# A change to a kernel

A Trainium2 kernel in raw Bass. Each change is traced through the code before it is run; then its result is given, and at the end why.

## The inputs

From the reference program:

~~~python
kernel_name = 'mk_sandwich_d1_jaxref_r8_37dac5'
~~~

The reference program's inputs, by name, type and shape:

~~~text
L0_attn_x: float32 [2, 1024, 128]
L0_attn_gamma_in: float32 [128]
L0_attn_Wq: float32 [128, 1024]
L0_attn_Wk: float32 [128, 1024]
L0_attn_Wv: float32 [128, 1024]
L0_attn_gnn_w: float32 [2, 64, 64]
L0_attn_gnn_b: float32 [2, 64]
L0_attn_lin_w: float32 [64, 64]
L0_attn_lin_b: float32 [64]
L0_attn_Wo: float32 [1024, 128]
L0_attn_gamma_out: float32 [128]
L0_ffn_wqkv: float32 [2, 128, 1536]
L0_ffn_q_scale: float32 [2, 64]
L0_ffn_k_scale: float32 [2, 64]
L0_ffn_wo: float32 [2, 512, 128]
L0_ffn_ln_g: float32 [2, 128]
L0_ffn_ln_b: float32 [2, 128]
L0_ffn_w1: float32 [2, 128, 682]
L0_ffn_b1: float32 [2, 682]
L0_ffn_w2: float32 [2, 341, 128]
L0_ffn_b2: float32 [2, 128]
~~~

## The kernel

This version passes the check below. Parts that the changes do not touch are left out, as marked.

~~~python
from contextlib import ExitStack
import numpy as np
import concourse.bass as bass
from concourse import mybir
F32 = mybir.dt.float32
F32R = mybir.dt.float32r
BF16 = mybir.dt.bfloat16
ACT = mybir.ActivationFunctionType
ALU = mybir.AluOpType
AX = mybir.AxisListType
P = 128
NB, NT, DM = 2, 1024, 128
NBLK = NT // P
HA, DH = 16, 64
HB = 8
INNER = HB * DH
HID = 341
# ... lines 18 to 20 left out
NH = NB * HA
NA = DEPTH * 16
NG = NA // 4
class Signal:
    def __init__(self, sem, events):
        self.sem = sem
        self.at = {key: i + 1 for i, key in enumerate(events)}
        self.n = 0
    def __getitem__(self, key):
        return self.sem, self.at.get(key, 0)
    def up(self, key):
        self.n += 1
        assert self.at[key] == self.n, (key, self.at[key], self.n)
        return self.sem
class Queue:
    def __init__(self, engine):
        self.e = engine
        self.met = {}
    def wait_ge(self, sem, value):
        if self.met.get(id(sem), 0) < value:
            self.met[id(sem)] = value
            self.e.wait_ge(sem, value)
class Steps:
    def __init__(self, sem):
        self.sem, self.n = sem, 0
    def up(self):
        self.n += 1
        return self.sem
    def now(self):
        return self.sem, self.n
def f32(ap):
    return ap.bitcast(F32)
def program(nc, I, OUT):
    with ExitStack() as ctx:
# ... lines 55 to 58 left out
        def sem(name):
            return ctx.enter_context(nc.semaphore(name))
        def signal(name, events):
            return Signal(sem(name), list(events))
# ... lines 63 to 65 left out
        def bank(k, n=1):
            return PS[:, k * 512:(k + n) * 512]
        x0 = sb(ctx, [P, 16, DM])
        identF = sb(ctx, [P, P])
        gam_in = sb(ctx, [P, 1])
        cm = sb(ctx, [P, 2, P])
        identR = sb(ctx, [P, P], F32R)
# ... lines 73 to 82 left out
        def sb1(shape, dt=F32):
            return sb(first, shape, dt)
        WqD = sb1([P, HA, DH])
        WkD = sb1([P, HA, DH])
        WV2 = sb1([P, HA, P])
        OF = [sb1([P, 8, P]) for _ in range(2)]
# ... lines 89 to 93 left out
        linb = sb1([DH, 1])
        gb = sb1([P, 2, DH])
# ... lines 96 to 115 stand in the diff
        Eh = sb1([P, EC], F32R)
        El = sb1([P, EC], F32R)
# ... lines 118 to 120 left out
        eD = [sb1([P, 8]) for _ in range(2)]
        RT = sb1([66, NT])
        RT2 = sb1([P, NT])
        gZ = [sb1([P, 4, 8]) for _ in range(2)]
# ... lines 125 to 144 left out
        KT = [tile(4 * (NT + DH)).rearrange("p (c n) -> p c n", c=4) for _ in range(NB)]
        QT = [tile(512).rearrange("p (c n) -> p c n", c=4) for _ in range(2)]
# ... lines 147 to 154 left out
        Z = [tile(8) for _ in range(2)]
# ... lines 156 to 177 left out
        NTL = len(tiles)
# ... lines 179 to 183 left out
        def due(k, o):
            q, r = divmod(k - 6, 4)
# ... lines 186 to 193 stand in the diff
        hops = [(t, k) for t in heads for k in (0, 2, 1, 3, 4, 5, 7, 9, 6, 8, 10, 11)]
        cores = [(a, j) for a in range(NA) for j in range(2)]
# ... lines 196 to 199 left out
        norms_ += [("mid", s, k) for k in (8, 10, 12, 14) for s in range(3)]
        norms_ += [("h", q) for q in range(5)] + [("h", 5), ("out", 4), ("h", 6), ("h", 7), ("out", 5), ("out", 6), ("out", 7)]
# ... lines 202 to 211 stand in the diff
        p_hop = signal("p_hop", hops)
        p_hopend = signal("p_hopend", halves)
        p_g2b = signal("p_g2b", heads)
        p_tT = signal("p_tT", halves)
        p_y = signal("p_y", halves)
# ... lines 217 to 225 stand in the diff
        a_ge1 = signal("a_ge1", halves)
        a_f2 = signal("a_f2", halves)
        a_g2 = signal("a_g2", halves)
        a_rt2 = signal("a_rt2", halves)
        a_ge2 = signal("a_ge2", heads)
        a_oft = signal("a_oft", halves)
# ... lines 232 to 238 stand in the diff
        d_nm = signal("d_nm", heads)
        d_ed = signal("d_ed", [(t, jb) for t in heads for jb in range(8)])
        d_el = signal("d_el", by_tile)
        d_ze = signal("d_ze", halves)
        d_deg = signal("d_deg", halves)
        d_pre = signal("d_pre", halves)
        d_o1 = signal("d_o1", halves)
        d_f2 = signal("d_f2", halves)
        d_gl = signal("d_gl", halves)
        d_p1 = signal("d_p1", heads)
        d_lin = signal("d_lin", ["LW", "LB", "ylin"])
        d_began = signal("d_began", range(2))
        d_y = signal("d_y", halves)
        d_var = signal("d_var", norms_)
        d_ln = signal("d_ln", norms_)
        d_res = signal("d_res", [("mid", k) for k in range(0, 16, 2)] + [("out", q) for q in range(4, 8)])
        w_half = signal("w_half", [0])
# ... lines 256 to 262 stand in the diff
        w_p2 = signal("w_p2", heads)
        fence = [Signal(sem("f_" + n), [0]) for n in ("pe", "dve", "act", "pool")]
# ... lines 265 to 303 left out
        w_tab = signal("w_tab", range(2))
        w_pw = signal("w_pw", blocks)
# ... lines 306 to 315 stand in the diff
        def x_ready(k0):
            return d_res["mid", k0 + 2]
# ... lines 318 to 335 left out
        def sync(e):
# ... lines 337 to 340 left out
            e.dma_start(identF[:], I["c_ident"]).then_inc(ld["id"], 16)
            e.dma_start(WqD[:], I["L0_attn_Wq"].rearrange("f (h d) -> f h d", h=HA)).then_inc(ld["wq"], 16)
            e.dma_start(WkD[:], I["L0_attn_Wk"].rearrange("f (h d) -> f h d", h=HA)).then_inc(ld["wk"], 16)
            e.dma_start(gam_in[:], I["L0_attn_gamma_in"].rearrange("(d a) -> d a", a=1)).then_inc(ld["gin"], 16)
            e.dma_start(Wv, I["L0_attn_Wv"]).then_inc(ld["wv"], 16)
            q.wait_ge(*d_zero["w0d"])
# ... lines 347 to 350 left out
            q.wait_ge(*d_zero["WG"])
# ... lines 352 to 359 left out
            for t in range(2):
                e.dma_start(gb[:, t, :], I["L0_attn_gnn_b"][t:t + 1, :].broadcast_to([P, DH])).then_inc(ld["gb"], 16)
# ... lines 362 to 367 stand in the diff
                e.dma_start(tab[:, f], I["c_rot"][f].rearrange("(k p) s d -> p k s d", p=P)).then_inc(ld["tab"], 16)
            for l in range(DEPTH):
                for s, name in enumerate(("L0_ffn_q_scale", "L0_ffn_k_scale")):
                    src = I[name][l:l + 1, :]
                    e.dma_start(qks[l][:, 0, s, :], src.broadcast_to([P, DH])).then_inc(ld[f"s{l}"], 16)
                    e.dma_start(qks[l][:, 1, s, 0:32], src[:, 32:64].broadcast_to([P, 32])).then_inc(ld[f"s{l}"], 16)
                    e.dma_start(qks[l][:, 1, s, 32:64], src[:, 0:32].broadcast_to([P, 32])).then_inc(ld[f"s{l}"], 16)
# ... lines 375 to 388 left out
                for f in range(2):
                    for c, n in CH:
                        src = I["L0_ffn_b1"][l, f * HID + c * P:f * HID + c * P + n].rearrange("(d a) -> d a", a=1)
                        e.dma_start(b1[l][0:n, 3 * f + c:3 * f + c + 1], src).then_inc(w, 16)
# ... lines 393 to 416 left out
        def tensor(e):
            q = Queue(e)
            def turn(g, b):
                q.wait_ge(ld["id"], 16)
# ... lines 421 to 426 left out
            def values():
                q.wait_ge(ld["wv"], 16)
                for g in range(2):
                    for r in range(4):
                        m = e.transpose(bank(4 + g)[:, r * P:(r + 1) * P], Wv[:, (4 * g + r) * P:(4 * g + r + 1) * P], identF[:])
                    m.then_inc(p_val.up(("T", g)), 1)
                q.wait_ge(*a_val["T", 1])
                q.wait_ge(ld["w0"], 32)
                for g in range(2):
# ... lines 436 to 438 left out
                    m.then_inc(p_val.up(("W", g)), 1)
            def linear(g, b):
# ... lines 441 to 444 left out
                elif g < 5:
# ... lines 446 to 449 left out
                    elif g > 1:
                        q.wait_ge(*a_lin[g - 2])
                    m = e.matmul(bank(b), LW[:], WO[0:DH, 4 * g - 4:4 * g, :], start=True, stop=True)
                else:
                    q.wait_ge(*d_vb[1, 1])
# ... lines 455 to 480 stand in the diff
                b, bk, w = t // HA, 6 + c, WR[t % RB]
                q.wait_ge(*d_turn[2 * b + c])
                q.wait_ge(*w_wr[t])
                if t == 0:
                    q.wait_ge(*a_val["W", c])
                elif t == 1:
                    q.wait_ge(*a_lin[3 - c])
                elif t == 2:
                    q.wait_ge(*d_o1[0, 1])
                else:
                    q.wait_ge(*d_y[t - 3, c])
                for k in range(4):
                    o = b * NT + (4 * c + k) * P
                    dst = bank(bk)[:, k * P:(k + 1) * P]
                    e.matmul(dst, xh[:, o:o + P], w[:, 0, :], start=True, stop=False)
                    e.matmul(dst, xh[:, o:o + P], w[:, 1, :], start=False, stop=False)
                    m = e.matmul(dst, xl[:, o:o + P], w[:, 0, :], start=False, stop=True)
                m.then_inc(p_pv.up((t, c)), 1)
            def smax(t, k):
                if t >= NH:
# ... lines 501 to 515 stand in the diff
                diag = c == ib // 4
                m = e.matmul(bank(b)[:, 0:hi - lo], Q1[r][:, ib * P:(ib + 1) * P], K1[r][:, lo:hi], start=True, stop=not diag)
# ... lines 518 to 552 stand in the diff
                m = e.matmul(b[:, 0:n], K2[r][:, jb * P:(jb + 1) * P], Q2[r][:, i0:i0 + n], start=False, stop=not diag)
                if diag:
                    m = e.matmul(b[:, 0:P], identB[:], cmB[:, 1, :], start=False, stop=True)
                m.then_inc(p_sc.up((t, k)), 1)
            def av(t, k):
                if t >= NH:
                    return
# ... lines 560 to 566 stand in the diff
                q.wait_ge(*d_vl[t, 1])
                dst = bank(4)[0:66, i0 - c * 512:512]
                e.matmul(dst, VH[r][:, jb, :], Eh[:, o:o + n], start=(jb == 0), stop=False)
                e.matmul(dst, VL[r][:, jb, :], Eh[:, o:o + n], start=False, stop=False)
                m = e.matmul(dst, VH[r][:, jb, :], El[:, o:o + n], start=False, stop=(jb == 4 * c + 3))
                if jb == 4 * c + 3:
                    m.then_inc(p_av.up((t, c)), 1)
            def graph1(t, c):
                if t >= NH:
                    return
                q.wait_ge(*a_rt[t, c])
# ... lines 578 to 591 left out
            def graph2(t, k):
                if not 0 <= t < NH:
                    return
# ... lines 595 to 601 stand in the diff
                e.matmul(dst, F2[:, jb, :], Eh[:, o:o + n], start=(jb == 0), stop=False)
                e.matmul(dst, F2[:, jb, :], El[:, o:o + n], start=False, stop=False).then_inc(p_hop.up((t, k)), 1)
                if jb == 4 * c + 3:
                    q.wait_ge(*d_gl[t, c])
                    for i in range(4):
                        m = e.matmul(bank(5)[:, i * P:(i + 1) * P], G2[:, 4 * c + i, :], identR[:], start=False, stop=(i == 3))
                    m.then_inc(p_hopend.up((t, c)), 1)
# ... lines 609 to 635 left out
                m.then_inc(p_y.up((t, c)), 1)
# ... lines 637 to 654 stand in the diff
                if t in (6, 7):
# ... lines 656 to 661 left out
                graph2(t - 1, 9)
# ... lines 663 to 708 left out
                av(t, 9)
# ... lines 710 to 727 stand in the diff
                graph2(t, 5)
                graph2(t, 7)
            q.wait_ge(*d_y[NH - 1, 1])
            e.transpose(bank(7)[:, 0:P], identF[:], identF[:]).then_inc(fence[0].up(0), 1)
# ... lines 732 to 756 left out
            def qkT(a, i):
# ... lines 758 to 761 left out
                src = qr[a % 2]
# ... lines 763 to 839 left out
            def gate(g, c, b=FB, free=None):
# ... lines 841 to 843 left out
                q.wait_ge(ld[f"w{l}_"], 192)
                e.matmul(bank(b)[0:n, :], w1[l][:, HID + c * P:HID + c * P + n], HF, start=True,
                         stop=True).then_inc(p_gate.up((g, c)), 1)
            def up(g, c, b=FB, free=None):
                l, n = g // 4, CH[c][1]
                q.wait_ge(*(free or fb_before(("up", g, c))))
                e.matmul(bank(b)[0:n, :], w1[l][:, c * P:c * P + n], HF, start=True, stop=True).then_inc(p_up.up((g, c)), 1)
# ... lines 851 to 912 left out
        def scalar(e):
            q = Queue(e)
            own = Steps(sem("s_act"))
            def turn(g):
# ... lines 917 to 919 left out
                e.activation(xh[:, g * 512:(g + 1) * 512], bank(b), ACT.Copy, scale=gam_in[:, 0:1]).then_inc(a_turn.up(g), 1)
            def values():
                for g in range(2):
                    q.wait_ge(*p_val["T", g])
                    e.copy(WvT[:, g * 512:(g + 1) * 512], bank(4 + g)).then_inc(a_val.up(("T", g)), 1)
                for g in range(2):
                    q.wait_ge(*p_val["W", g])
                    e.copy(WV2[:, 8 * g:8 * g + 8, DH:P], bank(6 + g).rearrange("p (h d) -> p h d", h=8)).then_inc(a_val.up(("W", g)), 1)
# ... lines 928 to 942 stand in the diff
                r = t % RB
                pv = bank(6 + c).rearrange("p (k d) -> p k d", k=4)
                ks = slice(4 * c, 4 * c + 4)
                q.wait_ge(*p_pv[t, c])
                q.wait_ge(*w_n2[t - RB, 1])
                q.wait_ge(*p_av[t - RB, 1])
# ... lines 949 to 959 stand in the diff
                c, jb, i0, n, o = tiles[k]
                b = bank(2 + k % 2)
                q.wait_ge(*p_sc[t, k])
                q.wait_ge(*(d_el[t, k - NS] if k >= NS else d_el[t - 1, k + NTL - NS]))
                q.wait_ge(*p_hop[t - 1, k])
                e.activation(Es[:, k % NS, 0:n], b[:, 0:n], ACT.Exp).then_inc(a_es.up((t, k)), 1)
                e.activation(Eh[:, o:o + n], b[:, 0:n], ACT.Exp).then_inc(a_eh.up((t, k)), 1)
            def av(t, c):
# ... lines 968 to 971 left out
                e.copy(RT[:, c * 512:(c + 1) * 512], bank(4)[0:66, :]).then_inc(a_rt.up((t, c)), 1)
            def feats(t, c):
# ... lines 974 to 981 left out
                e.copy(F2[:, ks, 0:DH], fF[u][:, ks, :]).then_inc(a_f2.up((t, c)), 1)
            def share(t, c):
# ... lines 984 to 988 left out
                e.copy(G2[:, ks, 0:DH], gf[:, ks, :]).then_inc(a_g2.up((t, c)), 1)
            def hopend(t, c):
# ... lines 991 to 994 left out
                e.copy(RT2[:, c * 512:(c + 1) * 512], bank(5)).then_inc(a_rt2.up((t, c)), 1)
# ... lines 996 to 1001 left out
            def tailT(t, c):
# ... lines 1003 to 1006 left out
                e.copy(OFT[:, c * 512:(c + 1) * 512], bank(6 + c)).then_inc(a_oft.up((t, c)), 1)
# ... lines 1008 to 1024 stand in the diff
                    turn(t - 4)
# ... lines 1026 to 1040 left out
                projv(t + 1, 0)
                av(t, 0)
                projv(t + 1, 1)
# ... lines 1044 to 1047 left out
                    linear(4, 6)
                scores(t, 9)
# ... lines 1050 to 1064 stand in the diff
            for f in fence:
                q.wait_ge(*f[0])
            def xT(g):
# ... lines 1068 to 1072 left out
                e.copy(HT[b][0:64, kb * P:kb * P + 512], bank(FB)[0:64, :])
                e.copy(HT[b][64:P, kb * P + 1:kb * P + 513], bank(FB)[64:P, :]).then_inc(a_xT.up(g), 1)
# ... lines 1075 to 1078 left out
            def values2(a):
# ... lines 1080 to 1084 left out
                e.copy(V[:, kb, :], bank(VB)).then_inc(a_vv.up(a), 1)
            def qkT(a, i):
# ... lines 1087 to 1091 left out
                dst = KT[b][:, :, DH + kb * P:DH + (kb + 1) * P] if i else QT[a % 2]
                e.copy(dst, bank(TB).rearrange("p (c n) -> p c n", c=4)).then_inc(a_qk.up((a, i)), 1)
            def exps(a):
# ... lines 1095 to 1097 left out
                for j in range(2):
# ... lines 1099 to 1101 left out
                    for c in range(4):
                        n = 4 * j + c
                        m = e.activation(E[u][:, n, :], bank(SB + j)[:, c * P:(c + 1) * P], ACT.Exp, bias=nmx[u][:, n:n + 1],
                                         scale=sc8[w][:, n:n + 1], accum_out=Z[u][:, n:n + 1])
# ... lines 1106 to 1114 left out
            def outT(a):
# ... lines 1116 to 1119 left out
                e.copy(OT, bank(OB)).then_inc(a_oT.up(a), 1)
            def shift(g, b=FB):
                q.wait_ge(*p_sh[g])
                q.wait_ge(*p_hT[g - 1])
                e.copy(H[:, :, 64:P], bank(b)[:, 0:256].rearrange("p (r d) -> p r d", r=4)).then_inc(a_sh.up(g), 1)
            def hT(g):
# ... lines 1126 to 1128 left out
                q.wait_ge(ld[f"w{l}_"], 192)
                e.activation(HF, bank(FB), ACT.Identity, bias=lnp[l][:, 1:2], scale=lnp[l][:, 0:1]).then_inc(a_hf.up(g), 1)
# ... lines 1131 to 1182 left out
        def gpsimd(e):
            q = Queue(e)
            own = Steps(sem("s_pool"))
# ... lines 1186 to 1188 left out
            def widen(t):
                if t >= NH:
# ... lines 1191 to 1202 stand in the diff
                q.wait_ge(*own.now())
                for i in range(2):
                    m = e.tensor_tensor(dst[1][i], src[i], dst[0][i].bitcast(F32), ALU.subtract)
                m.then_inc(w_wd.up(t), 1)
                q.wait_ge(ld["wv2"], 16)
                q.wait_ge(*a_val["W", 1])
                q.wait_ge(*p_pv[t - 2, 1])
# ... lines 1210 to 1222 stand in the diff
                ks = slice(4 * c, 4 * c + 4)
                q.wait_ge(*d_ze[t, c])
# ... lines 1225 to 1227 left out
                e.tensor_tensor(t1[:, ks, :], vW[t % RB][:, ks, :], gZ[t % 2][:, 1, ks].unsqueeze(2).broadcast_to([P, 4, DH]),
                                ALU.mult).then_inc(w_n2.up((t, c)), 1)
            def feats(t, c):
# ... lines 1231 to 1235 left out
                e.tensor_tensor(gf[:, ks, :], fF[u][:, ks, :], gZ[u][:, 1, ks].unsqueeze(2).broadcast_to([P, 4, DH]),
                                ALU.mult).then_inc(w_gf.up((t, c)), 1)
            def graph2b(t):
# ... lines 1239 to 1243 left out
                e.tensor_tensor(fF[u][:], fF[u][:], gb[:, 1:2, :].broadcast_to([P, 8, DH]), ALU.add).then_inc(w_fb.up(t), 1)
                q.wait_ge(*d_p1[t])
# ... lines 1246 to 1248 left out
            q.wait_ge(*w_half[0])
            power(("in", 0), 0, 4)
# ... lines 1251 to 1271 stand in the diff
                graph1(t, 1)
                widen(t + 3)
# ... lines 1274 to 1277 left out
            def part(l, f, s):
                q.wait_ge(ld["tab"], 32)
                q.wait_ge(ld[f"s{l}"], 96)
                m = e.tensor_tensor(tabl[l][:, f, :, s, :], tab[:, f, :, s, :], qks[l][:, f, s:s + 1, :].broadcast_to([P, 8, DH]), ALU.mult)
                if f and s:
                    m.then_inc(w_tab.up(l), 1)
# ... lines 1284 to 1316 left out
        def vector(e):
            q = Queue(e)
            own = Steps(sem("s_dve"))
            def ln_stats(key, src, a, z, twice=False):
                for k in range(a, z):
                    m = e.bn_stats(st6[:, k, :], src[:, k, :])
                m.then_inc(own.up(), 1)
                q.wait_ge(*own.now())
                for k in range(a, z):
                    m = e.bn_aggr(mv[:, k, :], st6[:, k, :])
                m.then_inc(own.up(), 1)
                q.wait_ge(*own.now())
                e.tensor_scalar(rs[:, a:z], mv[:, a:z, 1], 1.0 + EPS if twice else 1.0, EPS * EPS if twice else EPS,
                                ALU.mult, ALU.add).then_inc(d_var.up(key), 1)
# ... lines 1331 to 1339 left out
            def turn(g, b):
                sl = slice(g * 512, (g + 1) * 512)
                q.wait_ge(*a_turn[g])
                q.wait_ge(ld["gin"], 16)
                e.scalar_tensor_tensor(xl[:, sl], bank(b), gam_in[:, 0:1], f32(xh[:, sl]), ALU.mult,
                                       ALU.subtract).then_inc(d_turn.up(g), 1)
            def linear(g, b):
                q.wait_ge(*p_lin[g])
                if g == 0:
                    q.wait_ge(ld["lb"], 16)
                    q.wait_ge(*d_zero["lw"])
                    e.tensor_copy(LW[:, DH:P], bank(b)[0:DH, 0:DH]).then_inc(d_lin.up("LW"), 1)
                    e.tensor_copy(LBc[:], linb[:].broadcast_to([DH, P])).then_inc(d_lin.up("LB"), 1)
                else:
                    e.tensor_copy(ylin[:], bank(b)[:, 0:P]).then_inc(d_lin.up("ylin"), 1)
                    q.wait_ge(*d_lin["ylin"])
                    began(0)
# ... lines 1357 to 1375 stand in the diff
                r, ks = t % RB, slice(4 * c, 4 * c + 4)
                pv = bank(6 + c).rearrange("p (k d) -> p k d", k=4)
                q.wait_ge(*a_v[t, c])
                q.wait_ge(ld["gb"], 32)
                q.wait_ge(*d_pre[t - RB, 1])
                e.tensor_tensor(VL[r][:, ks, 0:DH], pv[:, :, 0:DH], f32(VH[r][:, ks, 0:DH]), ALU.subtract).then_inc(d_vl.up((t, c)), 1)
                e.tensor_tensor(vB[r][:, ks, :], pv[:, :, 0:DH], gb[:, 0:1, :].broadcast_to([P, 4, DH]), ALU.add).then_inc(d_vb.up((t, c)), 1)
            def smax(t, k):
                if t >= NH:
                    return
                ib, c = UNITS[k]
# ... lines 1387 to 1403 stand in the diff
                c, jb, i0, n, o = tiles[k]
                q.wait_ge(*a_es[t, k])
                if jb >= 4 * c:
                    q.wait_ge(*d_deg[t - 2, 1])
                    q.wait_ge(*(d_ed[t, jb - 1] if jb else d_ed[t - 1, 7]))
                    e.scalar_tensor_tensor(dscr[:], Es[:, k % NS, 0:P], 1.0, identF[:], ALU.mult, ALU.mult,
                                           accum_out=eD[t % 2][:, jb:jb + 1]).then_inc(d_ed.up((t, jb)), 1)
                q.wait_ge(*a_eh[t, k])
                e.tensor_tensor(El[:, o:o + n], Es[:, k % NS, 0:n], f32(Eh[:, o:o + n]), ALU.subtract).then_inc(d_el.up((t, k)), 1)
            def graph1(t, c):
# ... lines 1414 to 1426 left out
                q.wait_ge(*d_p1[t - 2])
                e.tensor_tensor(two(g[:, 1, ks]), z, ed, ALU.subtract).then_inc(d_ze.up((t, c)), 1)
                e.scalar_tensor_tensor(two(g[:, 3, ks]), z, 2.0, ed, ALU.mult, ALU.subtract).then_inc(own.up(), 1)
                deg = own.now()
                e.reciprocal(two(g[:, 2, ks]), z).then_inc(own.up(), 1)
# ... lines 1432 to 1435 left out
                e.tensor_tensor(four(t1[:, ks, :]), four(t1[:, ks, :]), pv[:, :, :, DH:P], ALU.add).then_inc(own.up(), 1)
                q.wait_ge(*own.now())
                q.wait_ge(*d_deg[t, c])
                e.tensor_tensor(t1[:, ks, :], t1[:, ks, :], g[:, 3, ks].unsqueeze(2).broadcast_to([P, 4, DH]),
                                ALU.mult).then_inc(own.up(), 1)
                q.wait_ge(*own.now())
# ... lines 1442 to 1445 left out
                e.tensor_tensor(four(OF[u][:, ks, 0:DH]), pv[:, :, :, 0:DH], four(g[:, 2, ks].unsqueeze(2).broadcast_to([P, 4, DH])),
                                ALU.mult).then_inc(d_o1.up((t, c)), 1)
            def feats(t, c):
# ... lines 1449 to 1452 left out
                e.tensor_tensor(F2[:, ks, DH:P], fF[t % 2][:, ks, :], f32(F2[:, ks, 0:DH]), ALU.subtract).then_inc(d_f2.up((t, c)), 1)
            def share(t, c):
# ... lines 1455 to 1459 left out
                e.tensor_tensor(G2[:, ks, DH:P], gf[:, ks, :], f32(G2[:, ks, 0:DH]), ALU.subtract).then_inc(d_gl.up((t, c)), 1)
            def graph2b(t):
# ... lines 1462 to 1465 left out
                e.tensor_tensor(t3[:], bank(5).rearrange("p (k d) -> p k d", k=8), gZ[t % 2][:, 3, :].unsqueeze(2).broadcast_to([P, 8, DH]),
                                ALU.mult).then_inc(d_p1.up(t), 1)
# ... lines 1468 to 1475 left out
            def onward(k0, s):
                key, z = ("mid", s, k0), k0 + 2
                if s == 0:
# ... lines 1479 to 1483 left out
                    e.tensor_tensor(Y[:, k0:z, :], Y[:, k0:z, :], gam_out[:].unsqueeze(1).broadcast_to([P, 2, DM]), ALU.mult).then_inc(own.up(), 1)
# ... lines 1485 to 1496 left out
            e.memset(w0d[:], 0.0).then_inc(d_zero.up("w0d"), 1)
            e.memset(WG[:], 0.0).then_inc(d_zero.up("WG"), 1)
            e.memset(ini[:, 0, :], 0.0)
            e.memset(ini[:, 1, :], 1.0).then_inc(own.up(), 1)
            q.wait_ge(*own.now())
# ... lines 1502 to 1509 stand in the diff
            turn(0, 0)
            turn(1, 1)
            q.wait_ge(ld["id"], 16)
            q.wait_ge(ld["cm"], 16)
# ... lines 1514 to 1529 stand in the diff
                if t in (6, 7):
# ... lines 1531 to 1567 left out
                scores(t, 11)
# ... lines 1569 to 1580 stand in the diff
                q.wait_ge(*f[0])
# ... lines 1582 to 1605 left out
            def norms(a):
# ... lines 1607 to 1613 left out
                e.tensor_tensor(kr, kr, ss[w][:, 8:16].unsqueeze(2).broadcast_to([P, 8, DH]), ALU.mult).then_inc(d_kn.up(a), 1)
                e.tensor_scalar(sc8[w].rearrange("p (j c) -> p c j", j=2), ss[w][:, 0:8].rearrange("p (c j) -> p c j", j=2),
                                8.0, None, ALU.mult).then_inc(d_sc8.up(a), 1)
            def softmax(a):
# ... lines 1618 to 1620 left out
                for j in range(2):
# ... lines 1622 to 1624 left out
                    e.tensor_reduce(nmx[u][:, n4], bank(SB + j).rearrange("p (c n) -> p c n", c=4), AX.X, ALU.max,
                                    negate=True).then_inc(own.up(), 1)
                    q.wait_ge(*own.now())
                    q.wait_ge(*d_sc8[a])
                    e.tensor_tensor(nmx[u][:, n4], nmx[u][:, n4], sc8[w][:, n4], ALU.mult).then_inc(d_mn.up((a, j)), 1)
            def normalise(a):
# ... lines 1631 to 1633 left out
                for j in range(2):
                    n4 = slice(4 * j, 4 * j + 4)
                    q.wait_ge(*a_ex[a, j])
                    e.reciprocal(rZ[u][:, n4], Z[u][:, n4]).then_inc(own.up(), 1)
                    q.wait_ge(*own.now())
                    e.tensor_tensor(E[u][:, n4, :], E[u][:, n4, :], rZ[u][:, n4].unsqueeze(2).broadcast_to([P, 4, P]),
                                    ALU.mult).then_inc(d_en.up((a, j)), 1)
# ... lines 1641 to 1654 left out
            def up(g, c, b=FB):
                l, n = g // 4, CH[c][1]
                q.wait_ge(*p_up[g, c])
                q.wait_ge(*a_ge[g])
                q.wait_ge(*p_dn[g - 1])
                q.wait_ge(*d_fz["PT"])
                q.wait_ge(ld[f"w{l}_"], 192)
                e.scalar_tensor_tensor(PT[0:n, c, :], bank(b)[0:n, :], b1[l][0:n, c:c + 1], GP[0:n, c, :],
                                       ALU.add, ALU.mult).then_inc(d_up.up((g, c)), 1)
# ... lines 1664 to 1732 left out
def constants():
# ... lines 1734 to 1753 left out
    sc = base[None, :].astype(np.float64) ** power[:, None].astype(np.float64)
    sc = np.concatenate([sc, sc], -1)
# ... lines 1756 to 1759 left out
def kernel(**inputs):
# ... lines 1761 to 1765 left out
    I = {k: nc.dram_tensor("in_" + k, a.shape, mybir.dt.from_np(a.dtype), kind="ExternalInput").ap() for k, a in arrays.items()}
# ... lines 1767 to 1770 left out
~~~

## The check

Each version is built for the chip and then run in the instruction-level simulator with its race detector on. The run must end, and the outputs must be finite and agree with the reference within bounds. A version can fail by a data race, a semaphore race, a deadlock, NaN or inf, wrong values, a read of memory that it has not written, or a refusal by the build. The simulator fills memory that was never written with NaN and refuses most reads of bytes that still belong to an earlier tile.

## Change 1, to the kernel above

~~~diff
--- before.py
+++ after.py
@@ -96,20 +96,21 @@
         cmB = sb1([P, 2, P], BF16)
         ini = sb1([P, 2, 66])
         RB = 2
-        K2 = [sb1([66, NT], F32R) for _ in range(RB)]
+        K2 = [sb1([65, NT], F32R) for _ in range(RB)]
         VH = [sb1([P, 8, 66], F32R) for _ in range(RB)]
         VL = [sb1([P, 8, 66], F32R) for _ in range(RB)]
-        NM = sb1([P, 8, 66], F32R)
+        MR = sb1([8, P], F32R)
+        qsc = sb1([P, 1])
         LW = sb1([DH, P])
         LBc = sb1([DH, P])
         ylin = sb1([P, P])
         xh, xl = sb1([P, 2048], F32R), sb1([P, 2048], F32R)
         Q1 = [sb1([P, NT], F32R) for _ in range(RB)]
         K1 = [sb1([P, NT], F32R) for _ in range(RB)]
-        Q2 = [sb1([66, NT], F32R) for _ in range(RB)]
+        Q2 = [sb1([65, NT], F32R) for _ in range(RB)]
         vB = [sb1([P, 8, DH]) for _ in range(RB)]
         vW = [sb1([P, 8, DH]) for _ in range(RB)]
-        WD = [sb1([P, 2, 2, P], F32R) for _ in range(2)]
+        WD = [sb1([P, 2, P], F32R) for _ in range(2)]
         WR = [sb1([P, 2, P], F32R) for _ in range(2)]
         nm = [sb1([P, 2, 8]) for _ in range(2)]
         EC = 4608
@@ -186,8 +187,6 @@
             q -= o // 4
             return [q] if k < NA and r == o % 4 and 0 <= q < NG else []
         heads = range(NH)
-        projs = [(0, "q", 0), (0, "k", 0), (0, "q", 1), (0, "k", 1), (1, "k", 0), (1, "q", 0), (1, "k", 1), (1, "q", 1)]
-        projs += [(t, w, c) for t in range(2, NH) for w in "qk" for c in range(2)]
         halves = [(t, c) for t in heads for c in range(2)]
         by_tile = [(t, k) for t in heads for k in range(NTL)]
         maxes = [(t, k) for t in heads for k in (range(NTL) if t == 0 else (0, 1, 2, 3, 4, 5, 6, 7, 8, 9, 11, 10))]
@@ -202,10 +201,10 @@
         p_turn = signal("p_turn", range(4))
         p_val = signal("p_val", [("T", 0), ("T", 1), ("W", 0), ("W", 1)])
         p_lin = signal("p_lin", range(6))
-        p_proj = signal("p_proj", projs)
+        p_proj = signal("p_proj", halves)
         p_pv = signal("p_pv", halves)
         p_max = signal("p_max", maxes)
-        p_row = signal("p_row", halves)
+        p_row = signal("p_row", heads)
         p_sc = signal("p_sc", by_tile)
         p_av = signal("p_av", halves)
         p_g1 = signal("p_g1", halves)
@@ -217,9 +216,9 @@
         a_turn = signal("a_turn", range(4))
         a_val = signal("a_val", [("T", 0), ("T", 1), ("W", 0), ("W", 1)])
         a_lin = signal("a_lin", range(1, 5))
-        a_hi = signal("a_hi", projs)
+        a_hi = signal("a_hi", halves)
         a_v = signal("a_v", halves)
-        a_row = signal("a_row", halves)
+        a_row = signal("a_row", heads)
         a_es = signal("a_es", by_tile)
         a_eh = signal("a_eh", by_tile)
         a_rt = signal("a_rt", halves)
@@ -232,7 +231,7 @@
         d_zero = signal("d_zero", ["w0d", "WG", "ini", "lw"])
         d_ident = signal("d_ident", ["R", "B", "cm"])
         d_turn = signal("d_turn", range(4))
-        d_low = signal("d_low", projs)
+        d_low = signal("d_low", halves)
         d_vl = signal("d_vl", halves)
         d_vb = signal("d_vb", halves)
         d_max = signal("d_max", maxes)
@@ -256,7 +255,6 @@
         w_rs = signal("w_rs", norms_)
         w_wd = signal("w_wd", heads)
         w_wr = signal("w_wr", heads)
-        w_q2 = signal("w_q2", halves)
         w_n2 = signal("w_n2", halves)
         w_gf = signal("w_gf", halves)
         w_fb = signal("w_fb", heads)
@@ -306,10 +304,19 @@
         w_sh = signal("w_sh", groups)
         s_out = sem("s_out")
         s_vs = [sem(f"vs{i}") for i in range(4)]
+        s_apart = [sem(f"s_apart{c}") for c in range(2)]
+        s_twice = [sem(f"s_twice{c}") for c in range(2)]
+        s_row = sem("s_row")
         ld = {n: sem("l_" + n) for n in ("xa", "xb", "xc", "id", "wq", "wk", "gin", "wv", "w0", "wv2", "cm", "wg", "ww1",
                                          "wo", "lw", "lb", "gb", "wqkv0", "wqkv1", "gout", "tab", "s0", "s1", "band", "shm",
                                          "wo0", "wo1", "w0_", "w1_")}
         ld_x = [(ld["xa"], 16), (ld["xb"], 16), (ld["xc"], 16), (ld["xc"], 16)]
+        def apart(t, c):
+            return s_apart[c], 32 * (t + 1)
+        def twice(t, c):
+            return s_twice[c], 32 * (t + 1)
+        def row_ready(t):
+            return s_row, 16 * (t + 1)
         def vs_ready(a):
             i = a % 4
             return s_vs[i], 16 * sum(1 if b % 8 == 7 else 2 for b in range(i, a + 1, 4))
@@ -362,6 +369,32 @@
             e.dma_start(wqkv0, I["L0_ffn_wqkv"][0]).then_inc(ld["wqkv0"], 16)
             e.dma_start(gam_out[:], I["L0_attn_gamma_out"].rearrange("(a d) -> a d", a=1).broadcast_to([P, DM])).then_inc(ld["gout"], 16)
             e.dma_start(x0[:, 8:16, :], x_tiles[:, 8:16, :]).then_inc(ld["xc"], 16)
+            def part(t):
+                r = t % RB
+                for c in range(2):
+                    sl = slice(c * 512, (c + 1) * 512)
+                    q.wait_ge(*a_hi[t, c])
+                    e.dma_start(f32(Q2[r][0:64, sl]), f32(K1[r][64:128, sl])).then_inc(s_apart[c], 16)
+                    q.wait_ge(*d_low[t, c])
+                    e.dma_start(f32(K2[r][0:64, sl]), f32(Q1[r][0:64, sl])).then_inc(s_apart[c], 16)
+            def double(t):
+                r = t % RB
+                for c in range(2):
+                    sl = slice(c * 512, (c + 1) * 512)
+                    q.wait_ge(*apart(t, c))
+                    e.dma_start(f32(K1[r][64:128, sl]), f32(K1[r][0:64, sl])).then_inc(s_twice[c], 16)
+                    e.dma_start(f32(Q1[r][0:64, sl]), f32(Q2[r][0:64, sl])).then_inc(s_twice[c], 16)
+            def mrow(t):
+                q.wait_ge(*a_row[t])
+                e.dma_start(f32(Q2[t % RB][64:65, :]).rearrange("a (k p) -> a k p", k=8), f32(MR[:])).then_inc(s_row, 16)
+            part(0)
+            double(0)
+            for t in range(NH):
+                if t + 1 < NH:
+                    part(t + 1)
+                mrow(t)
+                if t + 1 < NH:
+                    double(t + 1)
             for f in fence:
                 q.wait_ge(*f[0])
             for f in range(2):
@@ -455,26 +488,20 @@
                     for h in range(HA):
                         m = e.matmul(bank(b)[:, 0:P], LBc[:], WO[0:DH, h, :], start=(h == 0), stop=(h == HA - 1))
                 m.then_inc(p_lin.up(g), 1)
-            def proj(t, which, c, b):
-                if t >= NH:
-                    return
-                i = "kq".index(which)
+            def proj(t, c, b):
+                if t >= NH:
+                    return
                 x0_, x1_ = t // HA * NT + c * 512, t // HA * NT + (c + 1) * 512
                 q.wait_ge(*d_turn[2 * (t // HA) + c])
                 q.wait_ge(*w_wd[t])
-                if t == 0:
-                    if b > 3:
-                        q.wait_ge(*a_val["T", b - 4])
-                elif t == 1:
-                    q.wait_ge(*d_low[[(0, "q", 0), (0, "k", 0), (0, "q", 1), (0, "k", 1)][b - 2]])
-                elif which == "q":
+                if t == 1:
+                    q.wait_ge(*a_val["T", c])
+                elif t:
                     q.wait_ge(*a_eh[t - 2, 10 + c])
-                else:
-                    q.wait_ge(*d_max[t - 1, 10 + c])
-                e.matmul(bank(b), WD[t % RB][:, 0, i, :], xh[:, x0_:x1_], start=True, stop=False)
-                e.matmul(bank(b), WD[t % RB][:, 1, i, :], xh[:, x0_:x1_], start=False, stop=False)
-                e.matmul(bank(b), WD[t % RB][:, 0, i, :], xl[:, x0_:x1_], start=False,
-                         stop=True).then_inc(p_proj.up((t, which, c)), 1)
+                W = WD[t % RB]
+                e.matmul(bank(b), W[:, 0, :], xh[:, x0_:x1_], start=True, stop=False)
+                e.matmul(bank(b), W[:, 1, :], xh[:, x0_:x1_], start=False, stop=False)
+                e.matmul(bank(b), W[:, 0, :], xl[:, x0_:x1_], start=False, stop=True).then_inc(p_proj.up((t, c)), 1)
             def projv(t, c):
                 if t >= NH:
                     return
@@ -501,15 +528,13 @@
                     return
                 ib, c = UNITS[k]
                 r, b = t % RB, k % 2
-                q.wait_ge(*d_low[t, "q", 1])
-                q.wait_ge(*a_hi[t, "k", 1])
+                q.wait_ge(*twice(t, 0))
+                q.wait_ge(*twice(t, 1))
                 q.wait_ge(*d_ident["cm"])
                 if k >= 2:
                     q.wait_ge(*d_max[t, k - 2])
-                elif t >= 2:
-                    q.wait_ge(*d_low[t, "k", k])
-                elif t == 1:
-                    q.wait_ge(*d_max[0, 10 + k])
+                elif t:
+                    q.wait_ge(*d_max[t - 1, 10 + k])
                 else:
                     q.wait_ge(*d_turn[k])
                 lo, hi = c * 512, min((ib + 1) * P, (c + 1) * 512)
@@ -518,35 +543,27 @@
                 if diag:
                     m = e.matmul(bank(b)[:, hi - lo - P:hi - lo], identB[:], cmB[:, 0, :], start=False, stop=True)
                 m.then_inc(p_max.up((t, k)), 1)
-            def mrow(t, c):
+            def mrow(t):
                 if t >= NH:
                     return
                 q.wait_ge(*d_nm[t])
-                q.wait_ge(*d_ident["R"])
-                if c:
-                    q.wait_ge(*a_row[t, 0])
-                elif t:
-                    q.wait_ge(*a_rt[t - 1, 1])
-                else:
-                    q.wait_ge(*d_low[1, "k", 1])
-                for k in range(4):
-                    m = e.matmul(bank(4)[0:66, k * P:(k + 1) * P], NM[:, 4 * c + k, :], identR[:], start=True, stop=True)
-                m.then_inc(p_row.up((t, c)), 1)
+                q.wait_ge(ld["id"], 16)
+                q.wait_ge(*(a_rt[t - 1, 1] if t else d_low[1, 0]))
+                e.matmul(bank(4)[0:8, 0:P], nm[t % 2][:, 0, :], identF[:], start=True, stop=True).then_inc(p_row.up(t), 1)
             def scores(t, k):
                 if t >= NH:
                     return
                 r = t % RB
                 c, jb, i0, n, o = tiles[k]
-                q.wait_ge(*a_row[t, 1])
-                q.wait_ge(*w_q2[t, 1])
-                q.wait_ge(*d_low[t, "q", 1])
-                q.wait_ge(*d_low[t, "k", 1])
+                q.wait_ge(*row_ready(t))
+                q.wait_ge(*twice(t, 0))
+                q.wait_ge(*twice(t, 1))
                 if k >= 2:
                     q.wait_ge(*a_eh[t, k - 2])
                 elif t:
-                    q.wait_ge(*(d_low[t + 1, "q", k] if t + 1 < NH else a_eh[t - 1, 10 + k]))
+                    q.wait_ge(*(d_low[t + 1, k] if t + 1 < NH else a_eh[t - 1, 10 + k]))
                 else:
-                    q.wait_ge(*d_low[1, "kq"[k], 0])
+                    q.wait_ge(*d_low[0, k])
                 b = bank(2 + k % 2)
                 diag = jb >= 4 * c
                 e.matmul(b[:, 0:n], K1[r][:, jb * P:(jb + 1) * P], Q1[r][:, i0:i0 + n], start=True, stop=False)
@@ -560,7 +577,7 @@
                 r = t % RB
                 c, jb, i0, n, o = tiles[k]
                 if k == 0:
-                    q.wait_ge(*a_row[t, 1])
+                    q.wait_ge(*a_row[t])
                 if k == 4:
                     q.wait_ge(*a_rt[t, 0])
                 q.wait_ge(*d_el[t, k])
@@ -595,7 +612,7 @@
                 c, jb, i0, n, o = tiles[k]
                 q.wait_ge(*d_f2[t, jb // 4])
                 if k == 0:
-                    q.wait_ge(*(d_p1[t - 1] if t else d_low[1, "q", 1]))
+                    q.wait_ge(*(d_p1[t - 1] if t else d_low[1, 1]))
                 if k == 4:
                     q.wait_ge(*a_rt2[t, 0])
                 dst = bank(5)[:, i0 - c * 512:512]
@@ -637,18 +654,15 @@
             turn(0, 0)
             turn(1, 1)
             values()
-            proj(0, "q", 0, 2)
-            proj(0, "k", 0, 3)
-            proj(0, "q", 1, 4)
-            proj(0, "k", 1, 5)
+            for c in range(2):
+                proj(0, c, 2 + c)
+            for c in range(2):
+                proj(1, c, 4 + c)
+            for c in range(2):
+                projv(0, c)
             for k in range(NTL):
                 smax(0, k)
-                if k in (1, 3):
-                    projv(0, k // 2)
-                if k in (5, 6, 7, 8):
-                    proj(1, ("q", "k")[k % 2], (k - 5) // 2, k - 3)
-            mrow(0, 0)
-            mrow(0, 1)
+            mrow(0)
             for t in range(NH + 2):
                 smax(t + 1, 0)
                 scores(t, 0)
@@ -710,18 +724,15 @@
                 smax(t + 1, 11)
                 smax(t + 1, 10)
                 av(t, 7)
-                proj(t + 2, "q", 0, 2)
+                proj(t + 2, 0, 2)
                 av(t, 8)
+                proj(t + 2, 1, 3)
                 av(t, 10)
                 av(t, 11)
-                proj(t + 2, "q", 1, 3)
-                proj(t + 2, "k", 0, 0)
-                mrow(t + 1, 0)
+                graph2(t, 0)
+                mrow(t + 1)
                 graph1(t, 1)
-                proj(t + 2, "k", 1, 1)
-                graph2(t, 0)
                 graph2(t, 2)
-                mrow(t + 1, 1)
                 graph2(t, 1)
                 graph2(t, 3)
                 graph2(t, 4)
@@ -928,15 +939,13 @@
             def linear(g, b):
                 q.wait_ge(*p_lin[g])
                 e.copy(WO[DH:P, 4 * g - 4:4 * g, :], bank(b)[DH:P].rearrange("p (h d) -> p h d", h=4)).then_inc(a_lin.up(g), 1)
-            def proj(t, which, c, b):
-                if t >= NH:
-                    return
-                r = t % RB
-                T1, sc = (K1[r], 1.0) if which == "k" else (Q1[r], 0.125)
-                q.wait_ge(*p_proj[t, which, c])
+            def proj(t, c, b):
+                if t >= NH:
+                    return
+                q.wait_ge(*p_proj[t, c])
                 q.wait_ge(*p_sc[t - RB, NTL - 1])
                 q.wait_ge(*d_zero["ini"])
-                e.activation(T1[:, c * 512:(c + 1) * 512], bank(b), ACT.Copy, scale=sc).then_inc(a_hi.up((t, which, c)), 1)
+                e.activation(K1[t % RB][:, c * 512:(c + 1) * 512], bank(b), ACT.Copy, scale=qsc[:, 0:1]).then_inc(a_hi.up((t, c)), 1)
             def projv(t, c):
                 if t >= NH:
                     return
@@ -949,11 +958,13 @@
                 q.wait_ge(*d_zero["ini"])
                 e.copy(vW[r][:, ks, :], pv[:, :, DH:P])
                 e.copy(VH[r][:, ks, 0:DH], pv[:, :, 0:DH]).then_inc(a_v.up((t, c)), 1)
-            def mrow(t, c):
-                if t >= NH:
-                    return
-                q.wait_ge(*p_row[t, c])
-                e.copy(Q2[t % RB][64:66, c * 512:(c + 1) * 512], bank(4)[64:66, :]).then_inc(a_row.up((t, c)), 1)
+            def mrow(t):
+                if t >= NH:
+                    return
+                q.wait_ge(*p_row[t])
+                if t:
+                    q.wait_ge(*row_ready(t - 1))
+                e.copy(MR[:], bank(4)[0:8, 0:P]).then_inc(a_row.up(t), 1)
             def scores(t, k):
                 if t >= NH:
                     return
@@ -1008,17 +1019,13 @@
             turn(0)
             turn(1)
             values()
-            proj(0, "q", 0, 2)
-            proj(0, "k", 0, 3)
-            proj(0, "q", 1, 4)
-            proj(0, "k", 1, 5)
-            for k in range(NTL):
-                if k in (1, 3):
-                    projv(0, k // 2)
-                if k in (5, 6, 7, 8):
-                    proj(1, ("q", "k")[k % 2], (k - 5) // 2, k - 3)
-            mrow(0, 0)
-            mrow(0, 1)
+            for c in range(2):
+                proj(0, c, 2 + c)
+            for c in range(2):
+                proj(1, c, 4 + c)
+            for c in range(2):
+                projv(0, c)
+            mrow(0)
             for t in range(NH + 2):
                 scores(t, 0)
                 if t in (6, 7):
@@ -1050,15 +1057,12 @@
                 scores(t, 10)
                 scores(t, 11)
                 feats(t, 0)
-                proj(t + 2, "q", 0, 2)
+                proj(t + 2, 0, 2)
+                proj(t + 2, 1, 3)
                 av(t, 1)
-                proj(t + 2, "q", 1, 3)
-                proj(t + 2, "k", 0, 0)
+                mrow(t + 1)
                 share(t, 0)
                 gelu2(t - 1)
-                mrow(t + 1, 0)
-                proj(t + 2, "k", 1, 1)
-                mrow(t + 1, 1)
                 hopend(t, 0)
                 feats(t, 1)
             e.copy(fsc[:, 0:1], identF[:, 0:1]).then_inc(fence[2].up(0), 1)
@@ -1191,12 +1195,12 @@
                     return
                 h = t % HA
                 D, R = WD[t % 2], WR[t % 2]
-                src = [W[:, h:h + 1, :].broadcast_to([P, 2, DH]) for W in (WkD, WqD)]
-                dst = [[D[:, s, i, :].rearrange("p (a d) -> p a d", a=2) for i in range(2)] for s in range(2)]
+                src = [W[:, h, :] for W in (WkD, WqD)]
+                dst = [[D[:, s, i * DH:(i + 1) * DH] for i in range(2)] for s in range(2)]
                 q.wait_ge(ld["wq"], 16)
                 q.wait_ge(ld["wk"], 16)
                 if t >= 2:
-                    q.wait_ge(*p_proj[t - 2, "q" if t == 3 else "k", 1])
+                    q.wait_ge(*p_proj[t - 2, 1])
                 for i in range(2):
                     m = e.tensor_copy(dst[0][i], src[i])
                 m.then_inc(own.up(), 1)
@@ -1210,13 +1214,6 @@
                 e.tensor_copy(R[:, 0], WV2[:, h, :]).then_inc(own.up(), 1)
                 q.wait_ge(*own.now())
                 e.tensor_tensor(R[:, 1], WV2[:, h, :], R[:, 0].bitcast(F32), ALU.subtract).then_inc(w_wr.up(t), 1)
-            def upper(t, c):
-                if t >= NH:
-                    return
-                q.wait_ge(*a_hi[t, "q", 1])
-                q.wait_ge(*p_sc[t - RB, NTL - 1])
-                sl = slice(c * 512, (c + 1) * 512)
-                e.tensor_copy(Q2[t % RB][0:64, sl], f32(Q1[t % RB][0:64, sl])).then_inc(w_q2.up((t, c)), 1)
             def graph1(t, c):
                 if t >= NH:
                     return
@@ -1251,21 +1248,13 @@
             power(("in", 4), 4, 8)
             widen(0)
             widen(1)
-            upper(0, 0)
-            upper(0, 1)
-            upper(1, 0)
-            upper(1, 1)
             widen(2)
             for t in range(NH + 2):
-                if t > 0:
-                    upper(t + 1, 0)
                 if 2 <= t < 6:
                     power(("in", 4 + 2 * t), 4 + 2 * t, 6 + 2 * t)
                 if 18 <= t < 30:
                     k0 = 2 * ((t - 18) % 4)
                     power(("mid", (t - 18) // 4, k0), k0, k0 + 2)
-                if t > 0:
-                    upper(t + 1, 1)
                 graph1(t, 0)
                 graph2b(t - 1)
                 feats(t, 0)
@@ -1357,19 +1346,14 @@
             def began(b):
                 q.wait_ge(*d_turn[2 * b + 1])
                 e.tensor_copy(Y[:, 8 * b:8 * b + 8, :], ylin[:].unsqueeze(1).broadcast_to([P, 8, P])).then_inc(d_began.up(b), 1)
-            def lower(t, which, c, b):
-                if t >= NH:
-                    return
-                r = t % RB
-                sl = slice(c * 512, (c + 1) * 512)
-                q.wait_ge(*a_hi[t, which, c])
+            def lower(t, c, b):
+                if t >= NH:
+                    return
+                r, sl = t % RB, slice(c * 512, (c + 1) * 512)
+                q.wait_ge(*a_hi[t, c])
                 q.wait_ge(*p_sc[t - RB, NTL - 1])
-                if which == "k":
-                    m = e.tensor_tensor(K2[r][0:64, sl], bank(b)[0:64, :], f32(K1[r][0:64, sl]), ALU.subtract)
-                else:
-                    m = e.scalar_tensor_tensor(Q1[r][64:128, sl], bank(b)[64:128, :], 0.125, f32(Q1[r][64:128, sl]),
-                                               ALU.mult, ALU.subtract)
-                m.then_inc(d_low.up((t, which, c)), 1)
+                e.scalar_tensor_tensor(Q1[r][:, sl], bank(b), qsc[:, 0:1], f32(K1[r][:, sl]), ALU.mult,
+                                       ALU.subtract).then_inc(d_low.up((t, c)), 1)
             def projv(t, c):
                 if t >= NH:
                     return
@@ -1387,17 +1371,12 @@
                 n = nm[t % 2]
                 lo, hi = c * 512, min((ib + 1) * P, (c + 1) * 512)
                 q.wait_ge(*p_max[t, k])
-                q.wait_ge(*d_nm[t - 2])
+                q.wait_ge(*p_row[t - 2])
                 e.tensor_reduce(n[:, c, ib:ib + 1], bank(k % 2)[:, 0:hi - lo], AX.X, ALU.max, negate=True).then_inc(d_max.up((t, k)), 1)
                 if k != maxes[NTL * t + NTL - 1][1]:
                     return
                 q.wait_ge(*d_max[t, k])
-                q.wait_ge(*p_row[t - 1, 1])
-                e.tensor_tensor(n[:, 0, 4:8], n[:, 0, 4:8], n[:, 1, 4:8], ALU.min).then_inc(own.up(), 1)
-                q.wait_ge(*own.now())
-                e.tensor_copy(NM[:, :, 64], n[:, 0, :]).then_inc(own.up(), 1)
-                q.wait_ge(*own.now())
-                e.tensor_tensor(NM[:, :, 65], n[:, 0, :], f32(NM[:, :, 64]), ALU.subtract).then_inc(d_nm.up(t), 1)
+                e.tensor_tensor(n[:, 0, 4:8], n[:, 0, 4:8], n[:, 1, 4:8], ALU.min).then_inc(d_nm.up(t), 1)
             def scores(t, k):
                 if t >= NH:
                     return
@@ -1502,8 +1481,9 @@
             for i in range(RB):
                 e.tensor_copy(VL[i][:, :, 64:66], ini[:, 0:1, 0:2].broadcast_to([P, 8, 2]))
                 e.tensor_copy(VH[i][:, :, 64:66], ini[:, 1:2, 0:2].broadcast_to([P, 8, 2]))
-                e.tensor_copy(K2[i][64:66, :], ini[64:66, 1, 0:1].broadcast_to([2, NT]))
-            e.tensor_copy(NM[:, :, 0:64], ini[:, 0:1, 0:64].broadcast_to([P, 8, 64])).then_inc(d_zero.up("ini"), 1)
+                e.tensor_copy(K2[i][64:65, :], ini[64:65, 1, 0:1].broadcast_to([1, NT]))
+            e.memset(qsc[0:64, :], 1.0)
+            e.memset(qsc[64:P, :], 0.125).then_inc(d_zero.up("ini"), 1)
             e.memset(LW[:], 0.0).then_inc(d_zero.up("lw"), 1)
             normed(0, 4)
             normed(4, 4)
@@ -1514,16 +1494,14 @@
             e.tensor_copy(identR[:], identF[:]).then_inc(d_ident.up("R"), 1)
             e.tensor_copy(identB[:], identF[:]).then_inc(d_ident.up("B"), 1)
             e.tensor_copy(cmB[:], cm[:]).then_inc(d_ident.up("cm"), 1)
-            lower(0, "q", 0, 2)
-            lower(0, "k", 0, 3)
-            lower(0, "q", 1, 4)
-            lower(0, "k", 1, 5)
+            for c in range(2):
+                lower(0, c, 2 + c)
+            for c in range(2):
+                lower(1, c, 4 + c)
+            for c in range(2):
+                projv(0, c)
             for k in range(NTL):
                 smax(0, k)
-                if k in (1, 3):
-                    projv(0, k // 2)
-                if k in (5, 6, 7, 8):
-                    lower(1, ("q", "k")[k % 2], (k - 5) // 2, k - 3)
             for t in range(NH + 2):
                 smax(t + 1, 0)
                 scores(t, 0)
@@ -1569,12 +1547,10 @@
                 smax(t + 1, 11)
                 smax(t + 1, 10)
                 feats(t, 0)
-                lower(t + 2, "q", 0, 2)
-                lower(t + 2, "q", 1, 3)
+                lower(t + 2, 0, 2)
+                lower(t + 2, 1, 3)
                 share(t, 0)
-                lower(t + 2, "k", 0, 0)
                 graph1(t, 1)
-                lower(t + 2, "k", 1, 1)
                 feats(t, 1)
             e.tensor_copy(fsc[:, 2:3], identF[:, 0:1]).then_inc(fence[1].up(0), 1)
             for f in fence:
~~~

### Trace

1. Hunks in order.
- Tiles: K2/Q2 shrink to 65 rows, NM goes, MR [8,128] F32R and qsc [128,1] come, WD becomes [P,2,P].
- Keys: p_proj, a_hi and d_low become halves; p_row and a_row become heads; w_q2 goes.
- New semaphores: s_apart[2], s_twice[2], s_row.
- sync: part, double and mrow DMAs.
- tensor: proj in banks 2/3 (t=1 in 4/5), new smax waits, mrow in bank 4 [0:8], scores waits, av and graph2 waits, prologue and loop order.
- scalar: proj writes K1, mrow writes MR.
- gpsimd: widen fills half-width WD, upper is removed.
- vector: lower writes all of Q1, smax ends at the min, K2 row 64 and qsc are initialised, order changes.

2. Layout. `dst = D[:, s, i*DH:(i+1)*DH]` with src (WkD, WqD) puts k in output rows 0:64 and q in 64:128. qsc is 1.0 on 0:64 and 0.125 on 64:128. K1 becomes [k_hi; q_hi] and Q1 [k_lo; q_lo]. part copies q_hi to Q2[0:64] and k_lo to K2[0:64]. double copies k_hi to K1[64:128] and q_hi to Q1[0:64]. Final state: K1=[k_hi;k_hi], Q1=[q_hi;q_lo], K2=[k_lo;1], Q2=[q_hi;-max]. The sum is k_hi·q_hi + k_hi·q_lo + k_lo·q_hi - max, the same three products as before.

3. Does a single rounded max row lose accuracy? The old row had hi and lo parts in rows 64 and 65; MR is one F32R value. The same rounded value is added for every key of a query, so each exp of that query is scaled alike. Z, the diagonal and the numerators share the factor, and division by z removes it. No value fault.

4. Can s_apart be met by the wrong increments? Per c, part(t) adds 16+16. double(t) waits 32(t+1). part(t+1) is issued after double(t), so 32(t+1) has fully arrived first. At t=0 the wait is 32, at t=1 it is 64, at t=31 it is 1024. Each value needs all its DMAs, which meets the warning in the Trainium skill's DMA page about two DMAs sharing one semaphore.

5. s_twice is less obvious, since sync never waits on it. double(t+1) follows `q.wait_ge(*a_row[t])` inside mrow(t). a_row[t] needs p_row[t], then d_nm[t], then every d_max of t, then p_max, whose matmuls waited `twice(t, 0)` and `twice(t, 1)`. So both counts of t are complete before those of t+1 start. s_row: the DMA of t+1 follows a_row[t+1], and scalar waits `row_ready(t - 1)` before rewriting MR, so the count is settled and MR has been read.

6. Overwrites inside a head. double(t,c) replaces K1[64:128] after apart, so the Q2 copy has finished reading it; lower also read K1, and d_low was waited before the second part DMA. Q1[0:64] is replaced after the K2 copy landed. Q2[0:64] as a source landed under the same wait. The order is held by semaphores, not by the queue.

7. Overwrites across heads, t=2 on slot 0. Scalar writes K1[0] after `p_sc[0, 11]`; smax(0) and scores(0) precede it on PE, and tensor had waited twice(0). Q1[0] has the same wait in lower. Q2[0] and K2[0] are written after a_hi[2] and d_low[2], hence after p_sc[0,11]. The Q2[64:65] DMA of t follows a_row[t], later than scores(t-2). Closed.

8. Banks 2/3. proj(t≥2,c) waits a_eh[t-2,10+c], the last reader of bank 2+c; scores(t,k<2) waits d_low[t+1,k], or d_low[0,k] at t=0 and a_eh[t-1,10+k] in the last head. proj(1,c) in 4/5 waits a_val["T",c]. Bank 4 next: mrow(0) waits d_low[1,0], and lower had waited a_hi, so both readers are done. Bank 5 next: graph2(0,0) waits d_low[1,1]. mrow(t+1) waits a_rt[t,1]; av k=0 waits a_row[t]. Banks 0/1: smax waits d_max[t-1,10+k], and tile 10 is bank 0, tile 11 bank 1 despite the swapped order. d_turn covers t=0.

9. nm lifetime. The PE reads nm[t%2][:,0,:] after d_nm[t]. Vector rewrites slot t%2 only after p_row[t-2]. The min waits for the last d_max. Columns 0:4 come from c=0 alone, 4:8 from the min. Output [8,128] goes to MR[k,p], and the DMA lays k-major blocks along row 64, matching i = 128k+p.

10. qsc is written and read on vector, where the Trainium skill's VectorE page says program order does not protect a scalar operand. lower waits a_hi, and scalar waited d_zero["ini"], raised by the second memset. The first memset and the K2 copies precede it in the strict FIFO. The K2 ones row reaches tensor through the same chain and twice.

11. Deadlock, prologue. sync: part(0) needs proj(0); double(0); part(1) needs proj(1), which tensor issues before smax(0); mrow(0) needs a_row[0], reached after smax(0); double(1). Scalar and vector follow the same order. gb and wv2 loads needed by projv and widen are not behind this block as far as printed. Middle trip t=10: tensor issues proj(12,0/1), graph2(10,0), mrow(11), graph1(10,1). graph2(10,0) needs d_f2[10,0], which vector does before lower(12). Scalar does proj, av(10,1), mrow(11), then share. sync gets part(12), mrow(11), double(12), all before smax(12,0) of trip 11. Last trips: proj returns at t+2≥NH, and sync guards t+1<NH; no orphan.

12. Signal order: p_proj, a_hi and d_low rise as (t,0),(t,1); p_row and a_row per t; p_hop order is unchanged because graph2(t,0) still precedes graph2(t,2). A missing key would silently give 0, yet every printed use has the new key form. Hidden lines cannot be checked.

13. Legality. The DMAs are SP copies with f32 on both sides, so no cast, which the DMA page reserves to GpSimd. Partition moves go through dim 0. The row DMA has destination [1,8,128] against source [8,128]: equal element counts, but whether the builder wants equal shapes is not stated. Matmul reads as F32R bytes that a DMA wrote as F32; the values were rounded by scalar or vector first, so the numbers are right, and a builder objection is possible but unsupported. Space shrinks.

14. WD: widen(t) waits p_proj[t-2,1], which covers both halves by PE order. The removed upper wrote only Q2[0:64], now written by DMA.

15. Weighing. No printed line leaves an access open. The riskiest new access is double's overwrite of K1[64:128] and Q1[0:64], closed by `q.wait_ge(*apart(t, c))`. The remaining risk is a build refusal at the row DMA or at F32R data coming from DMA. The forecast is a pass.

Verdict before the run: it passes the check (chance of passing: 77 in 100).

### Result

The version passed the check. It also gave the right result on a Trainium2 chip.

## Why change 1 passed

A near version failed with a semaphore race:

~~~text
SemaphoreRace: SP (I-87) waits for semaphore $210 s_apart >= 32, which can be met by SP (I-79) (incremented it to 16), SP (I-81) (incremented it to 32) and also by SP (I-83) (incremented it to 48), SP (I-85) (incremented it to 64): on hardware the wait may pass after either.
~~~

From that version to this one:

~~~diff
--- before.py
+++ after.py
@@ -305,6 +305,6 @@
         s_out = sem("s_out")
         s_vs = [sem(f"vs{i}") for i in range(4)]
-        s_apart = sem("s_apart")
-        s_twice = sem("s_twice")
+        s_apart = [sem(f"s_apart{c}") for c in range(2)]
+        s_twice = [sem(f"s_twice{c}") for c in range(2)]
         s_row = sem("s_row")
         ld = {n: sem("l_" + n) for n in ("xa", "xb", "xc", "id", "wq", "wk", "gin", "wv", "w0", "wv2", "cm", "wg", "ww1",
@@ -313,7 +313,7 @@
         ld_x = [(ld["xa"], 16), (ld["xb"], 16), (ld["xc"], 16), (ld["xc"], 16)]
         def apart(t, c):
-            return s_apart, 32 * (2 * t + c + 1)
+            return s_apart[c], 32 * (t + 1)
         def twice(t, c):
-            return s_twice, 32 * (2 * t + c + 1)
+            return s_twice[c], 32 * (t + 1)
         def row_ready(t):
             return s_row, 16 * (t + 1)
@@ -375,7 +375,7 @@
                     sl = slice(c * 512, (c + 1) * 512)
                     q.wait_ge(*a_hi[t, c])
-                    e.dma_start(f32(Q2[r][0:64, sl]), f32(K1[r][64:128, sl])).then_inc(s_apart, 16)
+                    e.dma_start(f32(Q2[r][0:64, sl]), f32(K1[r][64:128, sl])).then_inc(s_apart[c], 16)
                     q.wait_ge(*d_low[t, c])
-                    e.dma_start(f32(K2[r][0:64, sl]), f32(Q1[r][0:64, sl])).then_inc(s_apart, 16)
+                    e.dma_start(f32(K2[r][0:64, sl]), f32(Q1[r][0:64, sl])).then_inc(s_apart[c], 16)
             def double(t):
                 r = t % RB
@@ -383,6 +383,6 @@
                     sl = slice(c * 512, (c + 1) * 512)
                     q.wait_ge(*apart(t, c))
-                    e.dma_start(f32(K1[r][64:128, sl]), f32(K1[r][0:64, sl])).then_inc(s_twice, 16)
-                    e.dma_start(f32(Q1[r][0:64, sl]), f32(Q2[r][0:64, sl])).then_inc(s_twice, 16)
+                    e.dma_start(f32(K1[r][64:128, sl]), f32(K1[r][0:64, sl])).then_inc(s_twice[c], 16)
+                    e.dma_start(f32(Q1[r][0:64, sl]), f32(Q2[r][0:64, sl])).then_inc(s_twice[c], 16)
             def mrow(t):
                 q.wait_ge(*a_row[t])
@@ -529,4 +529,5 @@
                 ib, c = UNITS[k]
                 r, b = t % RB, k % 2
+                q.wait_ge(*twice(t, 0))
                 q.wait_ge(*twice(t, 1))
                 q.wait_ge(*d_ident["cm"])
@@ -556,4 +557,5 @@
                 c, jb, i0, n, o = tiles[k]
                 q.wait_ge(*row_ready(t))
+                q.wait_ge(*twice(t, 0))
                 q.wait_ge(*twice(t, 1))
                 if k >= 2:
~~~

The easiest place to break is the hand-off in `double(t)`, which overwrites K1[64:128] and Q1[0:64] while DMAs of `part(t)` may still read K1[64:128], read Q1[0:64] or write Q2[0:64]. `q.wait_ge(*apart(t, c))` guards it. With `return s_apart[c], 32 * (t + 1)`, only the two DMAs of half c can add to that count, and part(t+1) is issued after double(t) has waited, so 32(t+1) means that all of them landed.

The near version kept one `s_apart` for both halves with `32 * (2 * t + c + 1)`. All four DMAs of part(0) are issued before double(0) waits for 32. The message names I-79 and I-81, likely half 0, and I-83 and I-85, likely half 1, as increments that can meet the wait in I-87. The rule is in the message and in the Trainium skill's DMA page: DMAs in flight complete in no fixed order, and completions of a later one can fill the count of an earlier one.

`s_twice` was split likewise. Since the count of half 1 then no longer includes the increments of half 0, smax and scores gained `q.wait_ge(*twice(t, 0))`. Reuse by the next head is held by double(t+1) standing after `q.wait_ge(*a_row[t])`, which follows the matmuls that waited both halves. A version with split semaphores but without that added wait was not run.

The trace in hindsight. The forecast was right. Steps 4 and 5 decided it: per half, part(t) adds 16+16, the waits are 32, 64 and, for t=31, 1024, and s_twice is held through a_row, d_nm and p_max. Step 6 closed the overwrites inside a head. The result settles the doubts of step 13: the [1,8,128] against [8,128] row DMA and F32R operands filled by DMA are accepted by the build and right in both runs. Step 11's remark on the wv2 load and step 12's on unseen keys rested on left-out lines.

To carry over. When compute copies become DMAs that share a completion semaphore, list every DMA that can be in flight at each wait; if one outside the waited set can add to the count and its increment is not ordered after those that the wait counts, the value proves nothing. After splitting a semaphore, check that each consumer waits on every part it reads.
